# Two-stage weight hand-over between images, warm-up matmuls before the second convolution, and a half-by-half range reduction of the last chunk

A Trainium2 kernel in raw Bass, reviewed for correctness before it was run.

## The reference

~~~python
import numpy as np
import jax
import jax.numpy as jnp
def _softmax(x, axis=-1):
    return jax.nn.softmax(x, axis=axis)
def _gelu(x):
    return jax.nn.gelu(x, approximate=True)
def _silu(x):
    return jax.nn.silu(x)
def _sigmoid(x):
    return jax.nn.sigmoid(x)
def _layernorm(x, axis=-1, eps=1e-5):
    m = jnp.mean(x, axis=axis, keepdims=True)
    v = jnp.var(x, axis=axis, keepdims=True)
    return (x - m) / jnp.sqrt(v + eps)
def _scatter_add(tgt, idx, src, axis=0):
    return tgt.at[idx].add(src)
def _segment_sum(src, seg, n):
    return jax.ops.segment_sum(src, seg, n)
kernel_name = 'mk_conv_preact_d2_conv_nchw16_3490d6'
def setup_inputs(seed: int = 0):
    np.random.seed(seed)
    _w = jnp.asarray
    def _rec_inputs():
        import jax
        import jax.numpy as jnp
        _gk = jax.random.key(seed)
        x = -7.109e-05 + 0.9999 * jax.random.normal(jax.random.fold_in(_gk, 1), (16, 16, 512, 512), jnp.float32)
        return x
    x = _rec_inputs()
    def _L0_conv_setup():
        import jax, jax.numpy as jnp
        import numpy as np
        B, C_IN, H, W = (16, 16, 512, 512)
        C_OUT, KH, KW = (16, 3, 3)
        N_EXPERTS = 3
        key = jax.random.key(seed)
        k1, k2, k3, k4 = jax.random.split(key, 4)
        x = jax.random.normal(k1, (B, C_IN, H, W), dtype=jnp.float32)
        fan_in = C_IN * KH * KW
        bound = np.sqrt(6.0 / fan_in)
        w_experts = jax.random.uniform(k2, (N_EXPERTS, C_OUT, C_IN, KH, KW), minval=-bound, maxval=bound, dtype=jnp.float32)
        bias = jnp.zeros((C_OUT,), dtype=jnp.float32)
        fc_bound = 1.0 / np.sqrt(C_IN)
        fc_w = jax.random.uniform(k3, (N_EXPERTS, C_IN), minval=-fc_bound, maxval=fc_bound, dtype=jnp.float32)
        fc_b = jnp.zeros((N_EXPERTS,), dtype=jnp.float32)
        return {'x': x, 'w_experts': w_experts, 'bias': bias, 'fc_w': fc_w, 'fc_b': fc_b}
    _L0_conv_all = _L0_conv_setup()
    _L0_conv_in = {k: v for k, v in _L0_conv_all.items() if k in ('w_experts', 'bias', 'fc_w', 'fc_b', )}
    del _L0_conv_all
    def _L1_conv_setup():
        import jax, jax.numpy as jnp
        from jax import lax
        import numpy as np
        ACTBIT = 8
        B, CIN, COUT, H, W, K = (32, 16, 16, 256, 256, 3)
        key = jax.random.key(seed)
        k1, k2, k3, k4 = jax.random.split(key, 4)
        x = jax.random.normal(k1, (B, CIN, H, W), dtype=jnp.float32)
        weight_int8 = jnp.round(jnp.clip(jax.random.normal(k2, (COUT, CIN, K, K)) * 40.0, -127.0, 127.0)).astype(jnp.float32)
        delta = jax.random.randint(k3, (COUT,), -8, -4).astype(jnp.float32)
        scale_weight = jnp.exp2(delta).astype(jnp.float32)
        bias = jax.random.normal(k4, (COUT,), dtype=jnp.float32)
        return {'x': x, 'weight_int8': weight_int8, 'scale_weight': scale_weight, 'bias': bias}
    _L1_conv_all = _L1_conv_setup()
    _L1_conv_in = {k: v for k, v in _L1_conv_all.items() if k in ('weight_int8', 'scale_weight', 'bias', )}
    del _L1_conv_all
    return {
        "x": x,
        "L0_conv_w_experts": _L0_conv_in["w_experts"],
        "L0_conv_bias": _L0_conv_in["bias"],
        "L0_conv_fc_w": _L0_conv_in["fc_w"],
        "L0_conv_fc_b": _L0_conv_in["fc_b"],
        "L1_conv_weight_int8": _L1_conv_in["weight_int8"],
        "L1_conv_scale_weight": _L1_conv_in["scale_weight"],
        "L1_conv_bias": _L1_conv_in["bias"],
    }
def reference(x, L0_conv_w_experts, L0_conv_bias, L0_conv_fc_w, L0_conv_fc_b, L1_conv_weight_int8, L1_conv_scale_weight, L1_conv_bias):
    import jax
    import jax.numpy as jnp
    def _L0_conv_ref(x, w_experts, bias, fc_w, fc_b):
        import jax, jax.numpy as jnp
        import numpy as np
        B, C_IN, H, W = (16, 16, 512, 512)
        C_OUT, KH, KW = (16, 3, 3)
        N_EXPERTS = 3
        pooled = x.mean(axis=(2, 3))
        routing = jax.nn.softmax(pooled @ fc_w.T + fc_b, axis=1)
        kernels = jnp.einsum('bn,noihw->boihw', routing, w_experts)
        xp = jnp.pad(x, ((0, 0), (0, 0), (1, 1), (1, 1)), mode='reflect')
        def conv_one(xi, ki):
            return jax.lax.conv_general_dilated(xi[None], ki, window_strides=(1, 1), padding='VALID', dimension_numbers=('NCHW', 'OIHW', 'NCHW'))[0]
        out = jax.vmap(conv_one)(xp, kernels)
        return out + bias[None, :, None, None]
    def _L1_conv_ref(x, weight_int8, scale_weight, bias):
        import jax, jax.numpy as jnp
        from jax import lax
        import numpy as np
        ACTBIT = 8
        B, CIN, COUT, H, W, K = (32, 16, 16, 256, 256, 3)
        n = 2.0 ** (ACTBIT - 1) - 1.0
        x_cl = jnp.transpose(x, (0, 2, 3, 1))
        scale_input = jnp.max(jnp.abs(x_cl)) / 2.0 ** (ACTBIT - 1)
        x_q = jnp.round(jnp.clip(x_cl / scale_input, -n, n))
        w_hwio = jnp.transpose(weight_int8, (2, 3, 1, 0))
        acc = lax.conv_general_dilated(x_q, w_hwio, window_strides=(1, 1), padding=((1, 1), (1, 1)), dimension_numbers=('NHWC', 'HWIO', 'NHWC'))
        out = acc * (scale_input * scale_weight) + bias
        return jnp.transpose(out, (0, 3, 1, 2))
    def _gn(v, G=8, eps=1e-5):
        B_, C_, H_, W_ = v.shape
        g = v.reshape(B_, G, C_ // G, H_, W_)
        m = jnp.mean(g, axis=(2, 3, 4), keepdims=True)
        s = jnp.var(g, axis=(2, 3, 4), keepdims=True)
        return ((g - m) / jnp.sqrt(s + eps)).reshape(v.shape)
    def _ln_c(v, eps=1e-6):
        m = jnp.mean(v, axis=1, keepdims=True)
        s = jnp.var(v, axis=1, keepdims=True)
        return (v - m) / jnp.sqrt(s + eps)
    def _ln_t(v, eps=1e-5):
        m = jnp.mean(v, axis=-1, keepdims=True)
        s = jnp.var(v, axis=-1, keepdims=True)
        return (v - m) / jnp.sqrt(s + eps)
    def _to_tokens(v):
        B_, C_, H_, W_ = v.shape
        return v.reshape(B_, C_, H_ * W_).transpose(0, 2, 1)
    def _from_tokens(t, like):
        B_, C_, H_, W_ = like.shape
        return t.transpose(0, 2, 1).reshape(B_, C_, H_, W_)
    x = x + _L0_conv_ref(_gn(x), L0_conv_w_experts, L0_conv_bias, L0_conv_fc_w, L0_conv_fc_b)
    x = x + _L1_conv_ref(_gn(x), L1_conv_weight_int8, L1_conv_scale_weight, L1_conv_bias)
    return x
_drawn_inputs = setup_inputs
def setup_inputs(seed=0):
    import zlib
    import numpy as np
    out = dict(_drawn_inputs(seed))
    spreads = {'L0_conv_bias': (0.0, 0.1), 'L0_conv_fc_b': (0.0, 0.1)}
    factors = {'L0_conv_fc_w': 60.795}
    for name, (base, spread) in spreads.items():
        noise = np.random.default_rng([zlib.crc32(name.encode()), seed]).standard_normal(out[name].shape)
        drawn = base * np.exp(spread * noise) if base else spread * noise
        out[name] = jnp.asarray(drawn.astype(out[name].dtype))
    for name, factor in factors.items():
        out[name] = (out[name] * factor).astype(out[name].dtype)
    return out
~~~

## The kernel before

This version passed the check below.

~~~python
import concourse.bass as bass
from concourse import mybir
from contextlib import ExitStack
B, C, H, W = 16, 16, 512, 512
E = 3
P = 128
R = P // C
Q = 4
KC = H // (R * Q)
N = B * KC
CW = Q * W
RING = 4
WP = W + 4
HALF = 2 * W
LEAD = 4
LEAD1 = 3
FETCH = 3
FETCH1 = 2
QMAX = 127.0
ROUND = 1.5 * 2 ** 23
AHEAD1 = 7
EPS = 1e-5
WCOLS = 6 * P
PER_PART = KC * CW
SETUP_LINKS = 1
COEF_LINKS = 19
AHEAD = 2
def conv_preact_pair(nc, x, w_experts, fc_w, columns, w_int8, consts, out):
    f32, f16, bf16 = mybir.dt.float32, mybir.dt.float16, mybir.dt.bfloat16
    ALU = mybir.AluOpType
    ACT = mybir.ActivationFunctionType
    AX = mybir.AxisListType.X
    x_rows = x.rearrange("b c (k q r) w -> b k q c r w", q=Q, r=R)
    out_rows = out.rearrange("b c (k q r) w -> b k q c r w", q=Q, r=R)
    mid = nc.dram_tensor("mid", [N - KC, P, CW], f32).ap()
    with ExitStack() as ctx:
        def sb(name, shape, dt):
            return ctx.enter_context(nc.sbuf_tensor(name, shape, dt))
        def sem(name):
            return ctx.enter_context(nc.semaphore(name))
        def sems(name, n):
            return [sem(f"{name}{i}") for i in range(n)]
        xs = sb("xs", [P, KC, CW], f32)
        hl = sb("hl", [P, 2, RING * Q, WP], f16)
        near = sb("near", [96, RING * Q, WP], f16)
        y = sb("y", [P, 2, CW], f32)
        q16 = hl[:, 0, :, :].bitcast(bf16)
        qnear = near[:, :, :].bitcast(bf16)
        we = sb("we", [P, E, WCOLS], f32)
        w32 = sb("w32", [P, WCOLS], f32)
        w16both = sb("w16both", [P, 2 * WCOLS], f16)
        w16, w16low = w16both[:, 0:WCOLS], w16both[:, WCOLS:]
        next16 = sb("next16", [P, 2 * WCOLS], f16)
        next16high, next16low = next16[:, 0:WCOLS], next16[:, WCOLS:]
        w8 = sb("w8", [P, WCOLS], bf16)
        zeros = sb("zeros", [C, WP], bf16)
        cst = sb("cst", [P, 4 * P + 32], f32)
        avg_group, avg_channel, ones_r, ident = (cst[:, i * P:(i + 1) * P] for i in range(4))
        pick = cst[:, 4 * P:4 * P + 32]
        ones_row = sb("ones_row", [1, P], f32)
        ones16 = sb("ones16", [P, 2, Q, 2], f16)
        minus_half = sb("minus_half", [P, B], f32)
        fcw = sb("fcw", [P, E], f32)
        cols = sb("cols", [P, E + 3], f32)
        fcb, bias0, bias1, scale_w = cols[:, 0:E], cols[:, E:E + 1], cols[:, E + 1:E + 2], cols[:, E + 2:E + 3]
        bias01 = sb("bias01", [P, 1], f32)
        bn = sb("bn", [P, KC * Q, 6], f32)
        st = sb("st", [P, 2], f32)
        g3 = sb("g3", [P, 3], f32)
        var = sb("var", [P, 1], f32)
        rstd = sb("rstd", [P, 1], f32)
        std = sb("std", [P, 1], f32)
        pooled = sb("pooled", [P, 1], f32)
        shift = sb("shift", [P, 1], f32)
        shift32 = sb("shift32", [32, 1], f32)
        vote = sb("vote", [P, E], f32)
        logit = sb("logit", [P, E], f32)
        top = sb("top", [P, 1], f32)
        expo = sb("expo", [P, E], f32)
        esum = sb("esum", [P, 1], f32)
        route = sb("route", [P, E], f32)
        y_bias = sb("y_bias", [P, 1], f32)
        sq_bias = sb("sq_bias", [P, 1], f32)
        sums = sb("sums", [P, 2 * KC], f32)
        squares = sb("squares", [P, 2 * KC], f32)
        maxs = sb("maxs", [P, N], f32)
        mins = sb("mins", [P, N], f32)
        tot = sb("tot", [P, 4, B], f32)
        grp = sb("grp", [P, 2, B], f32)
        tmp = sb("tmp", [P, 3, B], f32)
        rstd1 = sb("rstd1", [P, B], f32)
        q_scale = sb("q_scale", [P, B], f32)
        q_bias = sb("q_bias", [P, B], f32)
        peak = sb("peak", [P, 1], f32)
        peak0 = sb("peak0", [1, 1], f32)
        in_scale = sb("in_scale", [P, 1], f32)
        inv_scale = sb("inv_scale", [P, 1], f32)
        out_scale = sb("out_scale", [P, 1], f32)
        acc = ctx.enter_context(nc.psum_tensor("acc", [P, Q * W], f32))
        small = ctx.enter_context(nc.psum_tensor("small", [P, W], f32))
        consts_in = sem("consts_in")
        experts_in = sem("experts_in")
        x_in = sems("x_in", RING)
        near_in = sems("near_in", RING)
        mid_out = sems("mid_out", 2)
        high_done = sem("high_done")
        low_done = sem("low_done")
        pads_done = sem("pads_done")
        half_done = sem("half_done")
        conv_done = sem("conv_done")
        y_done = sem("y_done")
        range_done = sem("range_done")
        setup_done = sem("setup_done")
        bn_done = sem("bn_done")
        link_done = sem("link_done")
        stats_ready = sem("stats_ready")
        groups_ready = sem("groups_ready")
        var_ready = sem("var_ready")
        rstd_ready = sem("rstd_ready")
        votes_ready = sem("votes_ready")
        logits_ready = sem("logits_ready")
        logit_top = sem("logit_top")
        exp_ready = sem("exp_ready")
        w32_ready = sem("w32_ready")
        shift_ready = sem("shift_ready")
        w16_ready = sem("w16_ready")
        bias_ready = sem("bias_ready")
        quant_ready = sem("quant_ready")
        mid_in = sems("mid_in", RING)
        qnear_in = sems("qnear_in", RING)
        out_sent = sems("out_sent", RING)
        scaled_done = sem("scaled_done")
        clipped_done = sem("clipped_done")
        q16_done = sem("q16_done")
        q_half_done = sem("q_half_done")
        out_done = sem("out_done")
        near_parts = [3, 2, 2, 3]
        def fetch_near(sp, ring_of, dest, u, first, last, n_copies, done, edge):
            b0, d0 = u * Q, u * Q
            for g in range(n_copies):
                src = ring_of[g % 2]
                above, below = dest[32 * g:32 * g + C], dest[32 * g + C:32 * g + 2 * C]
                own = []
                if u == 0:
                    own.append((above[:, d0 + 1:d0 + Q, :], src[R - 1:P:R, b0:b0 + Q - 1, :]))
                    if not first:
                        own.append((above[:, d0:d0 + 1, :], src[R - 1:P:R, RING * Q - 1:RING * Q, :]))
                    elif edge is None:
                        own.append((above[:, d0:d0 + 1, :], src[1:P:R, b0:b0 + 1, :]))
                    else:
                        own.append((above[:, d0, :], edge))
                else:
                    own.append((above[:, d0:d0 + Q, :], src[R - 1:P:R, b0 - 1:b0 + Q - 1, :]))
                if u == RING - 1:
                    own.append((below[:, d0:d0 + Q - 1, :], src[0:P:R, b0 + 1:b0 + Q, :]))
                    if not last:
                        own.append((below[:, d0 + Q - 1:d0 + Q, :], src[0:P:R, 0:1, :]))
                    elif edge is None:
                        own.append((below[:, d0 + Q - 1:d0 + Q, :], src[R - 2:P:R, b0 + Q - 1:b0 + Q, :]))
                    else:
                        own.append((below[:, d0 + Q - 1, :], edge))
                else:
                    own.append((below[:, d0:d0 + Q, :], src[0:P:R, b0 + 1:b0 + Q + 1, :]))
                assert len(own) == near_parts[u]
                for to, of in own:
                    sp.dma_start(to, of).then_inc(done[u], 16)
        hl_parts = [hl[:, 0], hl[:, 1]]
        def blocks(t):
            return t.rearrange("p (q w) -> p q w", q=Q)
        with nc.Block() as block:
            @block.sync
            def _(sp):
                for to, of in ((w32[:], w_int8), (cst[:], consts), (fcw[:], fc_w), (cols[:], columns)):
                    sp.dma_start(to, of).then_inc(consts_in, 16)
                def load_x(b, k, u, group):
                    sp.wait_ge(x_in[u], 16 * Q * (group + 1))
                    for q in range(Q):
                        sp.dma_start(xs[:, k, q * W:(q + 1) * W], x_rows[b, k, q]).then_inc(x_in[u], 16)
                for u in range(RING):
                    sp.sem_inc(x_in[u], 16 * Q)
                for u in range(2):
                    sp.sem_inc(mid_out[u], 16)
                with sp.Fori(0, KC // RING) as j:
                    for u in range(RING):
                        load_x(0, j * RING + u, u, j)
                sp.dma_start(we[:], w_experts).then_inc(experts_in, 16)
                def fetch(b, j, u, first, last):
                    n = b * KC + j * RING + u
                    sp.wait_ge(pads_done, n + (1 if last else 2))
                    fetch_near(sp, hl_parts, near, u, first, last, 3, near_in, None)
                for u in range(RING):
                    if u < FETCH:
                        fetch(0, 0, u, u == 0, False)
                    sp.wait_ge(low_done, u + 1)
                    load_x(1, u, u, KC // RING)
                def step(b, j, u, last_group, left):
                    n = b * KC + j * RING + u
                    if left > 0:
                        sp.wait_ge(y_done, 2 * n + 2 + AHEAD)
                        sp.dma_start(mid[n], y[:, u % 2, :]).then_inc(mid_out[u % 2], 16)
                    c = u + FETCH
                    if not last_group:
                        if left > 0:
                            sp.wait_ge(low_done, n + LEAD + 1)
                            load_x(b + 1, (j + 1) * RING + u, u, (b + 1) * (KC // RING) + j + 1)
                        fetch(b, j + c // RING, c % RING, False, False)
                    elif c == RING - 1:
                        fetch(b, j, c, False, True)
                    elif left > 0:
                        fetch(b + 1, 0, c - RING, c == RING, False)
                    if last_group and left > 1:
                        sp.wait_ge(low_done, n + LEAD + 1)
                        load_x(b + 2, u, u, (b + 2) * (KC // RING))
                def image(b, left):
                    with sp.Fori(0, KC // RING - 1) as j:
                        for u in range(RING):
                            step(b, j, u, False, left)
                    for u in range(RING):
                        step(b, KC // RING - 1, u, True, left)
                with sp.Fori(0, B - 2) as b:
                    image(b, 2)
                image(B - 2, 1)
                image(B - 1, 0)
                for u in range(2):
                    sp.wait_ge(mid_out[u], 16 * ((N - KC) // 2 + 1))
                def fetch_q(u, first, last, made):
                    sp.wait_ge(q16_done, made)
                    fetch_near(sp, [q16], qnear, u, first, last, 1, qnear_in, zeros[:, :])
                for u in range(FETCH1):
                    fetch_q(u, u == 0, False, u + 2 + AHEAD)
                def step1(b, late, j, u, last_group, last_image, loads):
                    n = b * KC + j * RING + (u + late * KC)
                    c = u + FETCH1
                    last = last_group and c == RING - 1
                    made = n + FETCH1 + (1 if last and last_image else 2) + AHEAD
                    if not (last_group and c >= RING):
                        fetch_q(c % RING, False, last, made)
                    elif not last_image:
                        fetch_q(c - RING, c == RING, False, made)
                    if loads:
                        groups, place = divmod(u + AHEAD1, RING)
                        sp.wait_ge(out_sent[place], 16 * Q * (b * (KC // RING) + j + (late * (KC // RING) + groups - KC // RING + 1)))
                        k = j * RING + u + AHEAD1
                        sp.dma_start(xs[:, k % KC if isinstance(k, int) else k, :],
                                     mid[b * KC + j * RING + (AHEAD1 + u + (late - 1) * KC)]).then_inc(mid_in[place], 16)
                    sp.wait_ge(out_done, 2 * n + 2 + AHEAD)
                    for q in range(Q):
                        sp.dma_start(out_rows[b, j * RING + u, q], xs[:, j * RING + u, q * W:(q + 1) * W]).then_inc(out_sent[u], 16)
                def image1(b, late, first_image, last_image):
                    with sp.Fori(0, KC // RING - 2) as j:
                        for u in range(RING):
                            step1(b, late, j, u, False, last_image, not first_image)
                    for j in range(KC // RING - 2, KC // RING):
                        for u in range(RING):
                            own = j * RING + u + AHEAD1 < KC
                            step1(b, late, j, u, j == KC // RING - 1, last_image, not first_image if own else not last_image)
                image1(B - 1, 1 - B, True, False)
                with sp.Fori(0, B - 2) as b:
                    image1(b, 1, False, False)
                image1(B - 2, 1, False, True)
                for u in range(RING):
                    sp.wait_ge(out_sent[u], 16 * Q * (N // RING))
            @block.gpsimd
            def _(pool):
                def pads(n, u):
                    pool.wait_ge(low_done, n + 1)
                    at = slice(u * Q, (u + 1) * Q)
                    inner = hl[:, :, at, 3:W + 1:W - 3]
                    nc.gpsimd.tensor_tensor(hl[:, :, at, 1:W + 3:W + 1], inner, ones16[:], ALU.mult).then_inc(pads_done, 1)
                def inverse_std(b):
                    pool.wait_ge(var_ready, b + 1)
                    nc.gpsimd.tensor_tensor(rstd[:], var[:], minus_half[:, 0:1], ALU.pow).then_inc(rstd_ready, 1)
                pool.wait_ge(setup_done, 1)
                inverse_std(0)
                for u in range(LEAD):
                    pads(u, u)
                with pool.Fori(0, B - 1) as b:
                    with pool.Fori(0, KC // RING - 1) as j:
                        for u in range(RING):
                            pads(b * KC + j * RING + u + LEAD, u)
                    inverse_std(b + 1)
                    for u in range(LEAD):
                        pads(b * KC + KC + u, u)
                with pool.Fori(0, KC // RING - 1) as j:
                    for u in range(RING):
                        pads((B - 1) * KC + j * RING + u + LEAD, u)
                pool.wait_ge(var_ready, B + 1)
                nc.gpsimd.tensor_tensor(rstd1[:], tmp[:, 0, :], minus_half[:], ALU.pow).then_inc(rstd_ready, 1)
            @block.scalar
            def _(act):
                def high(b, k, u):
                    nc.scalar.activation(hl[:, 0, u * Q:(u + 1) * Q, 2:W + 2], blocks(xs[:, k, :]), ACT.Copy,
                                         scale=rstd[:]).then_inc(high_done, 1)
                def evacuate(b, j, u, halves=(0, 1), stays=False):
                    n = b * KC + j * RING + u
                    for h in halves:
                        if h == 0 and not stays:
                            act.wait_ge(mid_out[u % 2], 16 * (b * (KC // 2) + j * (RING // 2) + u // 2 + 1))
                            act.wait_ge(range_done, n - 2 + 1 + AHEAD)
                        act.wait_ge(half_done, 2 * n + h + 1)
                        at = slice(h * HALF, (h + 1) * HALF)
                        to = xs[:, j * RING + u, at] if stays else y[:, u % 2, at]
                        nc.scalar.activation(to, acc[:, at], ACT.Identity, bias=y_bias[:],
                                             accum_out=sums[:, bass.ds(2 * (j * RING + u) + h, 1)])
                        nc.scalar.activation(acc[:, at], acc[:, at], ACT.Square, bias=sq_bias[:],
                                             accum_out=squares[:, bass.ds(2 * (j * RING + u) + h, 1)]).then_inc(y_done, 1)
                def exponentials(b):
                    act.wait_ge(logit_top, b + 1)
                    nc.scalar.activation(expo[:], logit[:], ACT.Exp, accum_out=esum[:]).then_inc(exp_ready, 1)
                act.sem_inc(y_done, AHEAD)
                act.wait_ge(rstd_ready, 1)
                high(0, 0, 0)
                high(0, 1, 1)
                exponentials(0)
                high(0, 2, 2)
                high(0, 3, 3)
                act.wait_ge(bias_ready, 1)
                def neighbour_fetched(b, j, u):
                    act.wait_ge(near_in[u], 16 * 3 * near_parts[u] * (b * (KC // RING) + j + 1))
                def image(b, last_image):
                    with act.Fori(0, KC // RING - 1) as j:
                        for u in range(RING):
                            evacuate(b, j, u, stays=last_image)
                            neighbour_fetched(b, j + (u + 1) // RING, (u + 1) % RING)
                            high(b, j * RING + u + LEAD, u)
                    j = KC // RING - 1
                    evacuate(b, j, 0, stays=last_image)
                    evacuate(b, j, 1, stays=last_image)
                    if not last_image:
                        act.wait_ge(rstd_ready, b + 2)
                        high(b + 1, 0, 0)
                        neighbour_fetched(b, j, 2)
                        high(b + 1, 1, 1)
                    evacuate(b, j, 2, (0,), last_image)
                    if not last_image:
                        exponentials(b + 1)
                    evacuate(b, j, 2, (1,), last_image)
                    if not last_image:
                        neighbour_fetched(b, j, 3)
                        high(b + 1, 2, 2)
                    evacuate(b, j, 3, stays=last_image)
                    if not last_image:
                        high(b + 1, 3, 3)
                        act.wait_ge(bias_ready, b + 2)
                with act.Fori(0, B - 1) as b:
                    image(b, False)
                image(B - 1, True)
                act.wait_ge(quant_ready, 1)
                def scaled(b, late, j, u):
                    n = b * KC + j * RING + (u + late * KC)
                    if late == 1:
                        act.wait_ge(mid_in[u], 16 * (b * (KC // RING) + j + 1))
                    act.wait_ge(q16_done, n - 2 + 1 + AHEAD)
                    nc.scalar.activation(y[:, u % 2, :], xs[:, j * RING + u, :], ACT.Identity,
                                         scale=q_scale[:, bass.ds(b, 1)], bias=q_bias[:, bass.ds(b, 1)]
                                         ).then_inc(scaled_done, 1)
                with act.Fori(0, KC // RING) as j:
                    for u in range(RING):
                        scaled(B - 1, 1 - B, j, u)
                with act.Fori(0, B - 1) as b:
                    with act.Fori(0, KC // RING) as j:
                        for u in range(RING):
                            scaled(b, 1, j, u)
            @block.tensor
            def _(pe):
                def conv(b, j, u, halves=(0, 1)):
                    n = b * KC + j * RING + u
                    for h in halves:
                        if u == 0 and h == 0:
                            pe.wait_ge(w16_ready, b + 1)
                        if h == 0:
                            pe.wait_ge(near_in[u], 16 * 3 * near_parts[u] * (b * (KC // RING) + j + 1))
                        pe.wait_ge(y_done, 2 * (n - 1) + h + 1 + AHEAD)
                        two = (2 * h, 2 * h + 1)
                        for dx in range(3):
                            cols_ = slice(1 + dx, 1 + dx + W)
                            for i, (w_, part) in enumerate(((w16, 0), (w16, 1), (w16low, 0))):
                                for q in two:
                                    nc.tensor.matmul(acc[:, q * W:(q + 1) * W], w_[:, dx * P:(dx + 1) * P],
                                                     hl[:, part, u * Q + q, cols_], start=(dx == 0 and i == 0), stop=False)
                        for dx in range(3):
                            for q in two:
                                last = nc.tensor.matmul(acc[:, q * W:(q + 1) * W], w16[0:96, (3 + dx) * P:(4 + dx) * P],
                                                        near[0:96, u * Q + q, 1 + dx:1 + dx + W], start=False, stop=(dx == 2))
                        last.then_inc(half_done, 1)
                def group_means(b):
                    pe.wait_ge(stats_ready, b + 1)
                    nc.tensor.matmul(small[:, 0:2], avg_group, st[:], start=True, stop=True)
                    nc.tensor.matmul(small[:, 2:3], avg_channel, st[:, 0:1], start=True, stop=True).then_inc(groups_ready, 1)
                def logits(b):
                    pe.wait_ge(votes_ready, b + 1)
                    nc.tensor.matmul(small[:, 4:4 + E], ones_r, vote[:], start=True, stop=True)
                    nc.tensor.matmul(small[0:32, 8:9], pick, shift[:], start=True, stop=True).then_inc(logits_ready, 1)
                def shifts(b):
                    pe.wait_ge(w32_ready, b + 1)
                    for dx in range(3):
                        nc.tensor.matmul(small[:, 10:11], w32[:, dx * P:(dx + 1) * P], shift[:], start=(dx == 0), stop=False)
                    for dx in range(3):
                        last = nc.tensor.matmul(small[:, 10:11], w32[0:32, (3 + dx) * P:(4 + dx) * P], shift32[:],
                                                start=False, stop=(dx == 2))
                    last.then_inc(shift_ready, 1)
                group_means(0)
                logits(0)
                shifts(0)
                def image(b, last_image):
                    with pe.Fori(0, KC // RING - 1) as j:
                        for u in range(RING):
                            conv(b, j, u)
                    j = KC // RING - 1
                    conv(b, j, 0)
                    conv(b, j, 1)
                    if not last_image:
                        group_means(b + 1)
                    conv(b, j, 2, (0,))
                    if not last_image:
                        logits(b + 1)
                    conv(b, j, 2, (1,))
                    conv(b, j, 3, (0,))
                    if not last_image:
                        shifts(b + 1)
                    conv(b, j, 3, (1,))
                with pe.Fori(0, B - 1) as b:
                    image(b, False)
                image(B - 1, True)
                pe.wait_ge(stats_ready, B + 1)
                nc.tensor.matmul(small[:, 0:2 * B], avg_group, grp[:, :, :].rearrange("p a b -> p (a b)"), start=True, stop=True
                                 ).then_inc(groups_ready, 1)
                pe.wait_ge(stats_ready, B + 2)
                nc.tensor.matmul(small[0:1, P:2 * P], peak[:], ident, start=True, stop=True).then_inc(groups_ready, 1)
                pe.wait_ge(stats_ready, B + 3)
                nc.tensor.matmul(small[:, 2 * P:2 * P + 1], ones_row[:], peak0[:], start=True, stop=True).then_inc(groups_ready, 1)
                with pe.Fori(0, B) as b:
                    with pe.Fori(0, KC // RING) as j:
                        for u in range(RING):
                            n = b * KC + j * RING + u
                            pe.wait_ge(qnear_in[u], 16 * near_parts[u] * (b * (KC // RING) + j + 1))
                            for h in range(2):
                                pe.wait_ge(out_done, 2 * (n - 1) + h + 1 + AHEAD)
                                two = (2 * h, 2 * h + 1)
                                for dx in range(3):
                                    for q in two:
                                        nc.tensor.matmul(acc[:, q * W:(q + 1) * W], w8[:, dx * P:(dx + 1) * P],
                                                         q16[:, u * Q + q, 1 + dx:1 + dx + W], start=(dx == 0), stop=False)
                                for dx in range(3):
                                    for q in two:
                                        last = nc.tensor.matmul(acc[:, q * W:(q + 1) * W], w8[0:96, (3 + dx) * P:(4 + dx) * P],
                                                                qnear[0:96, u * Q + q, 1 + dx:1 + dx + W], start=False, stop=(dx == 2))
                                last.then_inc(q_half_done, 1)
            @block.vector
            def _(dve):
                done = [0]
                def link(ins, base):
                    done[0] += 1
                    ins.then_inc(link_done, 1)
                    dve.wait_ge(link_done, base + done[0])
                def statistics(b, c, at, group):
                    dve.wait_ge(x_in[at], 16 * Q * (group + 2))
                    for q in range(Q):
                        last = nc.vector.bn_stats(bn[:, bass.ds(c * Q + q, 1), :].rearrange("p a s -> p (a s)"),
                                                  xs[:, c, q * W:(q + 1) * W])
                    last.then_inc(bn_done, 1)
                def sample_base(b):
                    done[0] = 0
                    return b * COEF_LINKS + SETUP_LINKS
                def means(b, base):
                    link(nc.vector.bn_aggr(st[:], bn[:, :, :].rearrange("p n s -> p (n s)")), base)
                    nc.vector.scalar_tensor_tensor(out=st[:, 1:2], in0=st[:, 0:1], scalar=st[:, 0:1], in1=st[:, 1:2],
                                                   op0=ALU.mult, op1=ALU.add).then_inc(stats_ready, 1)
                def normaliser(b, base):
                    dve.wait_ge(groups_ready, b + 1)
                    link(nc.vector.tensor_copy(g3[:], small[:, 0:3]), base)
                    link(nc.vector.scalar_tensor_tensor(out=var[:], in0=g3[:, 0:1], scalar=g3[:, 0:1], in1=g3[:, 1:2],
                                                        op0=ALU.mult, op1=ALU.subtract), base)
                    nc.vector.tensor_scalar(var[:], var[:], -1.0, EPS, ALU.mult, ALU.add).then_inc(var_ready, 1)
                    dve.wait_ge(rstd_ready, b + 1)
                    link(nc.vector.reciprocal(std[:], rstd[:]), base)
                    link(nc.vector.tensor_scalar(pooled[:], g3[:, 2:3], g3[:, 0:1], rstd[:], ALU.subtract, ALU.mult), base)
                    link(nc.vector.tensor_tensor(shift[:], g3[:, 0:1], rstd[:], ALU.mult), base)
                    nc.vector.tensor_scalar(vote[:], fcw[:], pooled[:], None, ALU.mult).then_inc(votes_ready, 1)
                def routing_top(b, base):
                    dve.wait_ge(logits_ready, b + 1)
                    link(nc.vector.tensor_copy(shift32[:], small[0:32, 8:9]), base)
                    link(nc.vector.tensor_tensor(logit[:], small[:, 4:4 + E], fcb, ALU.add), base)
                    link(nc.vector.tensor_reduce(out=top[:], in_=logit[:], axis=AX, op=ALU.max), base)
                    nc.vector.tensor_scalar(logit[:], logit[:], top[:], None, ALU.subtract).then_inc(logit_top, 1)
                def routing(b, base):
                    dve.wait_ge(exp_ready, b + 1)
                    link(nc.vector.reciprocal(top[:], esum[:]), base)
                    link(nc.vector.tensor_scalar(route[:], expo[:], top[:], None, ALU.mult), base)
                    link(nc.vector.tensor_scalar(w32[:], we[:, 0, :], route[:, 0:1], None, ALU.mult), base)
                    for e in range(1, E):
                        last = nc.vector.scalar_tensor_tensor(out=w32[:], in0=we[:, e, :], scalar=route[:, e:e + 1], in1=w32[:],
                                                              op0=ALU.mult, op1=ALU.add)
                        if e < E - 1:
                            link(last, base)
                    last.then_inc(w32_ready, 1)
                def split_weights(b, base):
                    dve.wait_ge(shift_ready, b + 1)
                    link(nc.vector.scalar_tensor_tensor(out=w32[:, P:2 * P], in0=ident, scalar=std[:], in1=w32[:, P:2 * P],
                                                        op0=ALU.mult, op1=ALU.add), base)
                    link(nc.vector.tensor_copy(next16high, w32[:]), base)
                    link(nc.vector.tensor_tensor(next16low, w32[:], next16high, ALU.subtract), base)
                    link(nc.vector.tensor_copy(next16[64:96, 3 * P:WCOLS], next16[64:96, WCOLS + 3 * P:]), base)
                def switch_weights(b):
                    if not isinstance(b, int):
                        dve.wait_ge(half_done, 2 * KC * b)
                    nc.vector.tensor_copy(w16both[:], next16[:]).then_inc(w16_ready, 1)
                def totals(b):
                    dve.wait_ge(y_done, 2 * KC * (b + 1) + AHEAD)
                    nc.vector.tensor_reduce(out=tot[:, 0, bass.ds(b, 1)], in_=sums[:], axis=AX, op=ALU.add)
                    nc.vector.tensor_reduce(out=tot[:, 1, bass.ds(b, 1)], in_=squares[:], axis=AX, op=ALU.add)
                def biases(b, base):
                    link(nc.vector.tensor_scalar(y_bias[:], small[:, 10:11], -1.0, bias01[:], ALU.mult, ALU.add), base)
                    link(nc.vector.tensor_scalar(sq_bias[:], small[:, 10:11], -1.0, bias0, ALU.mult, ALU.add), base)
                    nc.vector.sem_inc(bias_ready, 1)
                    assert done[0] == COEF_LINKS, done
                def low(n, k, u):
                    dve.wait_ge(high_done, n + 1)
                    at = slice(u * Q, (u + 1) * Q)
                    nc.vector.scalar_tensor_tensor(out=hl[:, 1, at, 2:W + 2], in0=blocks(xs[:, k, :]), scalar=rstd[:],
                                                   in1=hl[:, 0, at, 2:W + 2], op0=ALU.mult, op1=ALU.subtract
                                                   ).then_inc(low_done, 1)
                def value_max(n, src):
                    dve.wait_ge(y_done, 2 * n + 2 + AHEAD)
                    nc.vector.tensor_reduce(out=maxs[:, bass.ds(n, 1)], in_=src, axis=AX, op=ALU.max)
                def value_min(n, src):
                    nc.vector.tensor_reduce(out=mins[:, bass.ds(n, 1)], in_=src, axis=AX, op=ALU.min
                                            ).then_inc(range_done, 1)
                def value_range(n, src):
                    value_max(n, src)
                    value_min(n, src)
                dve.sem_inc(range_done, AHEAD)
                nc.vector.memset(minus_half[:], -0.5)
                nc.vector.memset(ones_row[:], 1.0)
                nc.vector.memset(ones16[:], 1.0)
                nc.vector.memset(zeros[:], 0.0)
                nc.vector.memset(hl[:, :, :, 0:WP:WP - 1], 0.0)
                dve.wait_ge(consts_in, 16 * 4)
                nc.vector.tensor_tensor(bias01[:], bias0, bias1, ALU.add)
                link(nc.vector.tensor_copy(w8[:], w32[:]), 0)
                nc.vector.sem_inc(setup_done, 1)
                with dve.Fori(0, KC // RING) as j:
                    for u in range(RING):
                        statistics(0, j * RING + u, u, j)
                base = sample_base(0)
                dve.wait_ge(bn_done, KC)
                means(0, base)
                normaliser(0, base)
                low(0, 0, 0)
                routing_top(0, base)
                low(1, 1, 1)
                dve.wait_ge(experts_in, 16)
                routing(0, base)
                split_weights(0, base)
                switch_weights(0)
                low(2, 2, 2)
                low(3, 3, 3)
                biases(0, base)
                def step(b, j, u, chunks, last_image):
                    n = b * KC + j * RING + u
                    src = xs[:, j * RING + u, :] if last_image else y[:, u % 2, :]
                    value_max(n, src)
                    low(n + LEAD, j * RING + u + LEAD, u)
                    value_min(n, src)
                    for c in chunks:
                        statistics(b + 1, j * RING + c, c % RING, (b + 1) * (KC // RING) + j + c // RING)
                def image(b, last_image):
                    for u, chunks in enumerate(((0,), (1, 2), (3,), (4, 5))):
                        step(b, 0, u, () if last_image else chunks, last_image)
                    with dve.Fori(1, KC // RING - 2) as j:
                        for u in range(RING):
                            step(b, j, u, () if last_image else (u + 2,), last_image)
                    for u, chunks in enumerate(((2,), (3, 4), (5,), (6,))):
                        step(b, KC // RING - 2, u, () if last_image else chunks, last_image)
                    j = KC // RING - 1
                    n = b * KC + j * RING
                    if last_image:
                        for u in range(RING):
                            value_range(n + u, xs[:, j * RING + u, :])
                        totals(b)
                        return
                    value_max(n, y[:, 0 % 2, :])
                    base = sample_base(b + 1)
                    statistics(b + 1, KC - 1, RING - 1, (b + 1) * (KC // RING) + j)
                    dve.wait_ge(bn_done, KC * (b + 2))
                    value_min(n, y[:, 0 % 2, :])
                    means(b + 1, base)
                    normaliser(b + 1, base)
                    value_max(n + 1, y[:, 1 % 2, :])
                    low(n + 4, 0, 0)
                    routing_top(b + 1, base)
                    value_min(n + 1, y[:, 1 % 2, :])
                    low(n + 5, 1, 1)
                    routing(b + 1, base)
                    split_weights(b + 1, base)
                    low(n + 6, 2, 2)
                    switch_weights(b + 1)
                    value_max(n + 2, y[:, 2 % 2, :])
                    totals(b)
                    biases(b + 1, base)
                    value_min(n + 2, y[:, 2 % 2, :])
                    low(n + 7, 3, 3)
                    value_range(n + 3, y[:, 3 % 2, :])
                with dve.Fori(0, B - 1) as b:
                    image(b, False)
                image(B - 1, True)
                base = sample_base(B)
                dve.wait_ge(range_done, N + AHEAD)
                link(nc.vector.tensor_reduce(out=tot[:, 2, :], in_=maxs[:, :].rearrange("p (b k) -> p b k", b=B), axis=AX, op=ALU.max), base)
                link(nc.vector.tensor_reduce(out=tot[:, 3, :], in_=mins[:, :].rearrange("p (b k) -> p b k", b=B), axis=AX, op=ALU.min), base)
                link(nc.vector.tensor_scalar(grp[:, 0, :], tot[:, 0, :], 1.0 / PER_PART, bias1, ALU.mult, ALU.subtract), base)
                link(nc.vector.tensor_scalar(grp[:, 1, :], tot[:, 1, :], 1.0 / PER_PART, None, ALU.mult), base)
                nc.vector.sem_inc(stats_ready, 1)
                dve.wait_ge(groups_ready, B + 1)
                link(nc.vector.tensor_copy(grp[:, :, :].rearrange("p a b -> p (a b)"), small[:, 0:2 * B]), base)
                link(nc.vector.tensor_tensor(tmp[:, 1, :], grp[:, 0, :], grp[:, 0, :], ALU.mult), base)
                link(nc.vector.tensor_tensor(tmp[:, 0, :], grp[:, 1, :], tmp[:, 1, :], ALU.subtract), base)
                link(nc.vector.tensor_scalar(tmp[:, 0, :], tmp[:, 0, :], EPS, None, ALU.add), base)
                nc.vector.sem_inc(var_ready, 1)
                link(nc.vector.tensor_scalar(grp[:, 0, :], grp[:, 0, :], bias1, None, ALU.add), base)
                link(nc.vector.tensor_tensor(tmp[:, 1, :], tot[:, 2, :], grp[:, 0, :], ALU.subtract), base)
                link(nc.vector.tensor_tensor(tmp[:, 2, :], grp[:, 0, :], tot[:, 3, :], ALU.subtract), base)
                link(nc.vector.tensor_tensor(tmp[:, 1, :], tmp[:, 1, :], tmp[:, 2, :], ALU.max), base)
                dve.wait_ge(rstd_ready, B + 1)
                link(nc.vector.tensor_tensor(tmp[:, 1, :], tmp[:, 1, :], rstd1[:], ALU.mult), base)
                link(nc.vector.tensor_reduce(out=peak[:], in_=tmp[:, 1, :], axis=AX, op=ALU.max), base)
                nc.vector.sem_inc(stats_ready, 1)
                dve.wait_ge(groups_ready, B + 2)
                link(nc.vector.tensor_reduce(out=peak0[:], in_=small[0:1, P:2 * P], axis=AX, op=ALU.max), base)
                nc.vector.sem_inc(stats_ready, 1)
                dve.wait_ge(groups_ready, B + 3)
                link(nc.vector.tensor_scalar(in_scale[:], small[:, 2 * P:2 * P + 1], 1.0 / 128.0, None, ALU.mult), base)
                link(nc.vector.reciprocal(inv_scale[:], in_scale[:]), base)
                link(nc.vector.tensor_tensor(out_scale[:], in_scale[:], scale_w, ALU.mult), base)
                link(nc.vector.tensor_scalar(q_scale[:], rstd1[:], inv_scale[:], None, ALU.mult), base)
                link(nc.vector.tensor_tensor(q_bias[:], grp[:, 0, :], q_scale[:], ALU.mult), base)
                link(nc.vector.tensor_scalar(q_bias[:], q_bias[:], -1.0, None, ALU.mult), base)
                nc.vector.memset(q16[:, :, 1:W + 3:W + 1], 0.0)
                dve.sem_inc(out_done, AHEAD)
                dve.sem_inc(q16_done, AHEAD)
                dve.sem_inc(quant_ready, 1)
                def integers(n, u):
                    dve.wait_ge(scaled_done, n + 1)
                    nc.vector.tensor_scalar(y[:, u % 2, :], y[:, u % 2, :], QMAX, ROUND, ALU.min, ALU.add).then_inc(clipped_done, 1)
                    dve.wait_ge(clipped_done, n + 1)
                    nc.vector.tensor_scalar(q16[:, u * Q:(u + 1) * Q, 2:W + 2], blocks(y[:, u % 2, :]), ROUND - QMAX, ROUND,
                                            ALU.max, ALU.subtract).then_inc(q16_done, 1)
                for u in range(LEAD1):
                    integers(u, u)
                def step1(b, j, u, more):
                    n = b * KC + j * RING + u
                    for h in range(2):
                        dve.wait_ge(q_half_done, 2 * n + h + 1)
                        at = slice(h * HALF, (h + 1) * HALF)
                        nc.vector.scalar_tensor_tensor(out=xs[:, j * RING + u, at], in0=acc[:, at], scalar=out_scale[:],
                                                       in1=xs[:, j * RING + u, at], op0=ALU.mult, op1=ALU.add
                                                       ).then_inc(out_done, 1)
                        if more and h == 0:
                            integers(n + LEAD1, (u + LEAD1) % RING)
                with dve.Fori(0, B - 1) as b:
                    with dve.Fori(0, KC // RING) as j:
                        for u in range(RING):
                            step1(b, j, u, True)
                with dve.Fori(0, KC // RING - 1) as j:
                    for u in range(RING):
                        step1(B - 1, j, u, True)
                for u in range(RING):
                    step1(B - 1, KC // RING - 1, u, u == 0)
def _banded(kernels, copies):
    import numpy as np
    lead = kernels.shape[:-4]
    own = np.zeros(lead + (C, R, 3, C, R), kernels.dtype)
    near = np.zeros(lead + (8, C, 3, C, R), kernels.dtype)
    taps = np.moveaxis(kernels, (-4, -3, -2, -1), (-1, -3, -4, -2))
    for ro in range(R):
        for dy in range(3):
            ri = ro + dy - 1
            if 0 <= ri < R:
                own[..., :, ri, :, :, ro] = taps[..., dy, :, :, :]
            else:
                for copy in range(copies):
                    near[..., 2 * copy + (ri > 0), :, :, :, ro] = taps[..., dy, :, :, :]
    own = own.reshape(lead + (P, 3 * P))
    near = near.reshape(lead + (P, 3 * P))
    return np.concatenate([own, near], axis=-1)
def kernel(x, L0_conv_w_experts, L0_conv_bias, L0_conv_fc_w, L0_conv_fc_b, L1_conv_weight_int8, L1_conv_scale_weight,
           L1_conv_bias):
    import numpy as np
    import concourse.bacc as bacc
    from concourse.bass_utils import run_bass_kernel_spmd
    f32 = np.float32
    part = np.arange(P)
    consts = np.zeros((P, 4 * P + 32), f32)
    consts[:, 0:P] = (part[:, None] // (2 * R) == part[None, :] // (2 * R)) / f32(2 * R)
    consts[:, P:2 * P] = (part[:, None] // R == part[None, :] // R) / f32(R)
    consts[:, 2 * P:3 * P] = f32(1.0 / R)
    consts[:, 3 * P:4 * P] = np.eye(P, dtype=f32)
    consts[:, 4 * P:] = (part[:, None] // R == np.arange(32)[None, :] % C) / f32(R)
    def per_channel(a):
        return np.repeat(np.asarray(a).reshape(C, -1), R, axis=0)
    experts = np.ascontiguousarray(np.moveaxis(_banded(np.asarray(L0_conv_w_experts), 3), 0, 1))
    columns = np.concatenate([np.tile(np.asarray(L0_conv_fc_b)[None, :], (P, 1)), per_channel(L0_conv_bias),
                              per_channel(L1_conv_bias), per_channel(L1_conv_scale_weight)], axis=1)
    arrays = {
        "x": np.asarray(x),
        "w_experts": experts,
        "fc_w": np.ascontiguousarray(per_channel(np.asarray(L0_conv_fc_w).T)),
        "columns": np.ascontiguousarray(columns),
        "w_int8": _banded(np.asarray(L1_conv_weight_int8), 1),
        "consts": consts,
    }
    nc = bacc.Bacc("TRN2", target_bir_lowering=False, num_devices=1, dynamic_dma_scratch_size=1024)
    given = {name: nc.dram_tensor(f"in_{name}", a.shape, mybir.dt.from_np(a.dtype), kind="ExternalInput").ap()
             for name, a in arrays.items()}
    out = nc.dram_tensor("out", (B, C, H, W), mybir.dt.float32, kind="ExternalOutput").ap()
    conv_preact_pair(nc, given["x"], given["w_experts"], given["fc_w"], given["columns"], given["w_int8"],
                     given["consts"], out)
    result = run_bass_kernel_spmd(nc, [{f"in_{name}": a for name, a in arrays.items()}], core_ids=[0])
    return result.results[0]["out"]
~~~

## The change

The change shortens three idle stretches of the tensor engine. The fp16 weights of the next image are now switched in two steps: the own-row columns as soon as the previous image's last own-row product is done, and the neighbour columns after its last half. A burst of 40 unused matmuls runs before the quantised convolution so that the array's clock is already released when the real work begins. The maximum and minimum of the very last chunk are taken half by half, so the first half is reduced while the second is still being evacuated, and the second half's result is merged through `last_range`.

~~~diff
--- before.py
+++ after.py
@@ -19,8 +19,9 @@
 QMAX = 127.0
 ROUND = 1.5 * 2 ** 23
 AHEAD1 = 7
 EPS = 1e-5
+WARM = 40
 WCOLS = 6 * P
 PER_PART = KC * CW
 SETUP_LINKS = 1
 COEF_LINKS = 19
@@ -51,8 +52,9 @@
         w16both = sb("w16both", [P, 2 * WCOLS], f16)
         w16, w16low = w16both[:, 0:WCOLS], w16both[:, WCOLS:]
         next16 = sb("next16", [P, 2 * WCOLS], f16)
         next16high, next16low = next16[:, 0:WCOLS], next16[:, WCOLS:]
+        w16parts, next16parts = (t[:, :].rearrange("p (a c) -> p a c", a=2) for t in (w16both, next16))
         w8 = sb("w8", [P, WCOLS], bf16)
         zeros = sb("zeros", [C, WP], bf16)
         cst = sb("cst", [P, 4 * P + 32], f32)
         avg_group, avg_channel, ones_r, ident = (cst[:, i * P:(i + 1) * P] for i in range(4))
@@ -84,8 +86,9 @@
         sums = sb("sums", [P, 2 * KC], f32)
         squares = sb("squares", [P, 2 * KC], f32)
         maxs = sb("maxs", [P, N], f32)
         mins = sb("mins", [P, N], f32)
+        last_range = sb("last_range", [P, 2], f32)
         tot = sb("tot", [P, 4, B], f32)
         grp = sb("grp", [P, 2, B], f32)
         tmp = sb("tmp", [P, 3, B], f32)
         rstd1 = sb("rstd1", [P, B], f32)
@@ -122,9 +125,11 @@
         logit_top = sem("logit_top")
         exp_ready = sem("exp_ready")
         w32_ready = sem("w32_ready")
         shift_ready = sem("shift_ready")
-        w16_ready = sem("w16_ready")
+        own_products = sem("own_products")
+        own_weights = sem("own_weights")
+        near_weights = sem("near_weights")
         bias_ready = sem("bias_ready")
         quant_ready = sem("quant_ready")
         mid_in = sems("mid_in", RING)
         qnear_in = sems("qnear_in", RING)
@@ -362,23 +367,27 @@
                         for u in range(RING):
                             scaled(b, 1, j, u)
             @block.tensor
             def _(pe):
-                def conv(b, j, u, halves=(0, 1)):
+                def conv(b, j, u, halves=(0, 1), last_half=None):
                     n = b * KC + j * RING + u
                     for h in halves:
                         if u == 0 and h == 0:
-                            pe.wait_ge(w16_ready, b + 1)
+                            pe.wait_ge(own_weights, b + 1)
                         if h == 0:
                             pe.wait_ge(near_in[u], 16 * 3 * near_parts[u] * (b * (KC // RING) + j + 1))
                         pe.wait_ge(y_done, 2 * (n - 1) + h + 1 + AHEAD)
                         two = (2 * h, 2 * h + 1)
                         for dx in range(3):
                             cols_ = slice(1 + dx, 1 + dx + W)
                             for i, (w_, part) in enumerate(((w16, 0), (w16, 1), (w16low, 0))):
                                 for q in two:
-                                    nc.tensor.matmul(acc[:, q * W:(q + 1) * W], w_[:, dx * P:(dx + 1) * P],
-                                                     hl[:, part, u * Q + q, cols_], start=(dx == 0 and i == 0), stop=False)
+                                    last = nc.tensor.matmul(acc[:, q * W:(q + 1) * W], w_[:, dx * P:(dx + 1) * P],
+                                                            hl[:, part, u * Q + q, cols_], start=(dx == 0 and i == 0), stop=False)
+                        if h == last_half:
+                            last.then_inc(own_products, 1)
+                        if u == 0 and h == 0:
+                            pe.wait_ge(near_weights, b + 1)
                         for dx in range(3):
                             for q in two:
                                 last = nc.tensor.matmul(acc[:, q * W:(q + 1) * W], w16[0:96, (3 + dx) * P:(4 + dx) * P],
                                                         near[0:96, u * Q + q, 1 + dx:1 + dx + W], start=False, stop=(dx == 2))
@@ -417,9 +426,9 @@
                     conv(b, j, 2, (1,))
                     conv(b, j, 3, (0,))
                     if not last_image:
                         shifts(b + 1)
-                    conv(b, j, 3, (1,))
+                    conv(b, j, 3, (1,), last_half=None if last_image else 1)
                 with pe.Fori(0, B - 1) as b:
                     image(b, False)
                 image(B - 1, True)
                 pe.wait_ge(stats_ready, B + 1)
@@ -428,8 +437,10 @@
                 pe.wait_ge(stats_ready, B + 2)
                 nc.tensor.matmul(small[0:1, P:2 * P], peak[:], ident, start=True, stop=True).then_inc(groups_ready, 1)
                 pe.wait_ge(stats_ready, B + 3)
                 nc.tensor.matmul(small[:, 2 * P:2 * P + 1], ones_row[:], peak0[:], start=True, stop=True).then_inc(groups_ready, 1)
+                for i in range(WARM):
+                    nc.tensor.matmul(acc[:, (i % Q) * W:(i % Q + 1) * W], w16[:, 0:P], w16[:, 0:W], start=True, stop=True)
                 with pe.Fori(0, B) as b:
                     with pe.Fori(0, KC // RING) as j:
                         for u in range(RING):
                             n = b * KC + j * RING + u
@@ -501,11 +512,15 @@
                     link(nc.vector.tensor_copy(next16high, w32[:]), base)
                     link(nc.vector.tensor_tensor(next16low, w32[:], next16high, ALU.subtract), base)
                     link(nc.vector.tensor_copy(next16[64:96, 3 * P:WCOLS], next16[64:96, WCOLS + 3 * P:]), base)
                 def switch_weights(b):
-                    if not isinstance(b, int):
+                    first = isinstance(b, int)
+                    if not first:
+                        dve.wait_ge(own_products, b)
+                    nc.vector.tensor_copy(w16parts[:, :, 0:3 * P], next16parts[:, :, 0:3 * P]).then_inc(own_weights, 1)
+                    if not first:
                         dve.wait_ge(half_done, 2 * KC * b)
-                    nc.vector.tensor_copy(w16both[:], next16[:]).then_inc(w16_ready, 1)
+                    nc.vector.tensor_copy(w16[:, 3 * P:WCOLS], next16high[:, 3 * P:WCOLS]).then_inc(near_weights, 1)
                 def totals(b):
                     dve.wait_ge(y_done, 2 * KC * (b + 1) + AHEAD)
                     nc.vector.tensor_reduce(out=tot[:, 0, bass.ds(b, 1)], in_=sums[:], axis=AX, op=ALU.add)
                     nc.vector.tensor_reduce(out=tot[:, 1, bass.ds(b, 1)], in_=squares[:], axis=AX, op=ALU.add)
@@ -574,10 +589,16 @@
                         step(b, KC // RING - 2, u, () if last_image else chunks, last_image)
                     j = KC // RING - 1
                     n = b * KC + j * RING
                     if last_image:
-                        for u in range(RING):
+                        for u in range(RING - 1):
                             value_range(n + u, xs[:, j * RING + u, :])
+                        for h in range(2):
+                            src = xs[:, KC - 1, h * HALF:(h + 1) * HALF]
+                            greatest, least = (last_range[:, 0:1], last_range[:, 1:2]) if h else (maxs[:, N - 1:N], mins[:, N - 1:N])
+                            dve.wait_ge(y_done, 2 * N - 1 + h + AHEAD)
+                            nc.vector.tensor_reduce(out=greatest, in_=src, axis=AX, op=ALU.max)
+                            nc.vector.tensor_reduce(out=least, in_=src, axis=AX, op=ALU.min).then_inc(range_done, 1)
                         totals(b)
                         return
                     value_max(n, y[:, 0 % 2, :])
                     base = sample_base(b + 1)
@@ -604,11 +625,13 @@
                 with dve.Fori(0, B - 1) as b:
                     image(b, False)
                 image(B - 1, True)
                 base = sample_base(B)
-                dve.wait_ge(range_done, N + AHEAD)
+                dve.wait_ge(range_done, N + 1 + AHEAD)
                 link(nc.vector.tensor_reduce(out=tot[:, 2, :], in_=maxs[:, :].rearrange("p (b k) -> p b k", b=B), axis=AX, op=ALU.max), base)
                 link(nc.vector.tensor_reduce(out=tot[:, 3, :], in_=mins[:, :].rearrange("p (b k) -> p b k", b=B), axis=AX, op=ALU.min), base)
+                link(nc.vector.tensor_tensor(tot[:, 2, B - 1:B], tot[:, 2, B - 1:B], last_range[:, 0:1], ALU.max), base)
+                link(nc.vector.tensor_tensor(tot[:, 3, B - 1:B], tot[:, 3, B - 1:B], last_range[:, 1:2], ALU.min), base)
                 link(nc.vector.tensor_scalar(grp[:, 0, :], tot[:, 0, :], 1.0 / PER_PART, bias1, ALU.mult, ALU.subtract), base)
                 link(nc.vector.tensor_scalar(grp[:, 1, :], tot[:, 1, :], 1.0 / PER_PART, None, ALU.mult), base)
                 nc.vector.sem_inc(stats_ready, 1)
                 dve.wait_ge(groups_ready, B + 1)
~~~

## The check

The check is the build for the chip, then a run in the instruction-level simulator with its race detector on. The run must end, and the outputs must be finite and agree with the reference within bounds. The ways it can end:

A. it passes
B. a data race: two accesses to the same memory (SBUF, PSUM or DRAM) that nothing orders, a PSUM bank conflict among them
C. a semaphore race: a wait that different increments can meet, or an increment or clear that is not ordered with a wait and can change what the wait sees
D. deadlock or hang: instructions wait on each other for ever, whether the build finds the cycle, the simulator stops, or the run times out
E. NaN or inf turns up in an output or on the way
F. wrong values: finite, but they differ from the reference by more than the check allows
G. a read of memory that was never written or still holds another tile's data, or an access out of bounds
H. the build refuses the kernel: no space, an operand or instruction that the hardware rules do not allow, or a check of the builder such as low-precision accumulation
I. the chip stops the program with an error

## The review, before the run

The weight hand-over carries the most risk.

**Own columns of `w16both`.** DVE writes them with `tensor_copy(w16parts[:, :, 0:3 * P], ...)`, which is columns 0–383 and 768–1151. PE reads them as `w_[:, dx * P:(dx + 1) * P]` from `w16` and `w16low`, which is exactly those ranges.
- Write after read: DVE does `wait_ge(own_products, b)`. The increment sits on the last own-row matmul (dx=2, i=2, second q) of `conv(b, j, 3, (1,), last_half=...)`, and matmuls complete in order.
- Counts: one increment per non-last image makes 15. The waits are 1 to 15, because `switch_weights(b + 1)` passes the image number. The increment is outside the inner `Fori` and inside the outer one.
- Read after write: PE waits `own_weights >= b + 1`, and 16 increments meet waits up to 16.

**Neighbour columns.** While DVE writes the own columns, PE may still read `w16[0:96, (3 + dx) * P:...]`, columns 384–767. These lie between the two written blocks, so the bytes are disjoint. Only a detector using bounding spans would object. The earlier version already ran `pads`, which spans both parts of `hl`, beside PE reads of other ring slots, and it passed.
- The neighbour copy waits `half_done >= 2 * KC * b`, every half of the previous image. PE waits `near_weights >= b + 1` between the own and neighbour products of u=0, h=0.
- `w16low[:, 3 * P:]` is now never written. The low neighbour weights travel in partitions 64–95 of `next16high`, and no matmul reads that region of `w16low`.

**Deadlock.** DVE already waited on `half_done` at this point, and `own_products` precedes that count, so no new upstream need appears. PE's mid-group wait needs only a copy whose own wait concerns the previous image. `link_done` is unaffected: `COEF_LINKS` is still 19.

**`next16`.** The last `link` in `split_weights` orders its writes before both copies. Both copies precede the next image's writes on the same in-order engine.

**Warm-up matmuls.** They write all four banks of `acc`. PE has passed `stats_ready >= B + 3`. DVE raises that only after `totals(B - 1)` waited for y_done 514, the final value, so every ScalarE read and in-place Square on `acc` has finished.
- DVE next reads `acc` after `q_half_done`, which the warm-up does not raise.
- Real groups begin with `start=(dx == 0)` in each bank, so the leftovers are overwritten in PE order.
- The operands `w16[:, 0:P]` and `w16[:, 0:W]` are written on all 128 partitions, finite, and within 768 columns. The output is 512 fp32 columns, one bank.

**Last chunk range.** With N=256 the waits are 2N−1+h+2 = 513 and 514. After the first half of chunk 255, y_done is 2+510+1 = 513, which matches. DVE reads columns 0–1023 of `xs[:, 15]` while ScalarE writes 1024–2047.
- `range_done` totals 2+255+2 = 259, and the wait is `N + 1 + AHEAD` = 259. ScalarE skips its `range_done` wait when `stays` holds, so the extra count misleads nobody.
- Both columns of `last_range` are written at h=1 and covered by that wait. The two merges touch only `tot[:, 2/3, B - 1:B]`, each under `link`, before `tmp` uses them. The links after `sample_base(B)` have no count assertion.

**Space.** SBUF comes to about 226 KB of 229,376 bytes per partition, the 1 KB scratch aside, and `last_range` adds 8 bytes before padding. Net two more semaphores leaves roughly 54, under the 256 on the core, of which some are reserved.

**Numerics.** Weights and extrema are the same values as before.

**Least trusted place.** This is the overlap of the strided own-column copy with PE's neighbour reads, which rests on exact footprints. Worked out by columns, they never meet.

Chances: A 92%, B 3%, C 1%, D 1%, E 0.5%, F 1%, G 0.5%, H 0.8%, I 0.2%.

Forecast: A

## The result

The version passed the check.

## Which parts matter

Each of these was run through the same check:

- the change without its part at lines 379 to 421 (from `nc.tensor.matmul(acc[:, q * W:(q + 1) * W], w_[:, dx * P:(dx + 1) * P]`) of the kernel before: failed with a data race ("RaceCondition: Single-core race (core 0) / READ(w16both) without proper synchronization with prior op WRITE(w16both) which is DVE instruction #97, but this READ is only synchronized with DVE instructions through #96. / Prior Instruction I-5020 : DVE TensorCopy out=[dt.float16@w16both_set+384:[[1536, 128], [1, 384]]] in=[dt.float16@next16_set+384:[[1536, 128], [1, 384]]]  update:S[near_weights]++1")

## Why

**Neighbour weights, read after write.** This is the only place where a run with a part left out decides.
- PE now starts an image once `own_weights` allows it. The neighbour products are held by `pe.wait_ge(near_weights, b + 1)`, placed between the two product groups of u=0, h=0.
- Without the part at lines 379 to 421, the `own_weights` wait stays but this wait goes. That run failed with a data race: the read of `w16both` was "only synchronized with DVE instructions through #96", and the unsynchronised write is the copy that carries `S[near_weights]++1`.
- The numbers can be counted from the code, starting at one and leaving out waits and bare increments. Setup has 7 instructions, `bn_stats` 64, `means` 2, `normaliser` 7, the first `low` 1, `routing_top` 4, the second `low` 1, `routing` 5 and `split_weights` 4, which makes 95. The own copy is then #96 and the neighbour copy #97, both from `switch_weights(0)`.
- The race therefore appears at the first hand-over.

**Own columns, write after read.** DVE runs `dve.wait_ge(own_products, b)` before overwriting columns 0–383 and 768–1151.
- The increment is on the last own-row matmul of `conv(b, j, 3, (1,), ...)`, once per non-last image. That gives 15 increments for waits of 1 to 15.
- The same left-out part also removed this increment, but the race was reported first, so that run says nothing about it. Without the increment alone, DVE's first wait on `own_products` would never be met, and PE would later wait on `own_weights` for ever (not run).

**Own copy beside neighbour reads.** After `own_products`, PE may still read columns 384–767 while DVE writes on both sides of them. Nothing orders these accesses and nothing needs to, since the bytes are disjoint. The passing run shows the detector accepts this, although the copy's outer span encloses the columns being read.

**Neighbour columns, write after read.** The second copy waits `half_done` at `2 * KC * b`, which is 32 halves per finished image. A count taken before the final half would let it overwrite weights still in use (not run).

**`next16` reused.** PE's shift matmuls for the next image come after convolutions that waited for both copies of the current one. `split_weights` writes `next16` only after `shift_ready`, so both reads of the old contents have completed.

**Warm-up matmuls on `acc`.** PE has passed `stats_ready` at `B + 3`. DVE raises that only after `totals(B - 1)` waited for `y_done` = 2·16·16 + 2 = 514, the final count, so ScalarE has finished with `acc`. The real groups start with `start=(dx == 0)` in each bank and overwrite the leftovers. Placing the burst before the `stats_ready` wait at `B + 1` would lose this cover (not run).

**Last chunk in halves.** The waits are 513 and 514. After the first half of chunk 255, `y_done` is 2 + 510 + 1 = 513. `range_done` ends at 2 + 255 + 2 = 259, and the wait is `N + 1 + AHEAD` = 259. Left at `N + AHEAD`, that wait could pass before the reductions into `last_range` had finished, and the merges would then rest on the two linked reductions that stand between (not run). The merges touch only column `B - 1` of rows 2 and 3 of `tot`.

**Not settled.** No separate run tested `own_products`, the `half_done` wait, the warm-up burst or the new `range_done` count. The pass and the arithmetic carry those. No timing is shown.

## On a chip

No chip run is shown, so neither the result on silicon nor any gain in speed is settled. The Trainium skill's TensorE page says that PE can pull weight loads ahead of matmuls in flight, and nothing shown tests how that meets the new mid-group wait on `near_weights`.

## The review in hindsight

The forecast was right. The deciding step was to split `w16both` by columns and give each block its own pair of waits. The sentence "PE waits `near_weights >= b + 1` between the own and neighbour products of u=0, h=0" names the wait whose removal, together with the rest of its part, produced a data race on that copy.

The place given the least trust, the strided copy beside PE's neighbour reads, was closed on exact footprints and on the earlier `pads` pattern. The pass confirms it for the simulator's race detector.

One argument was thinner than the code allows. For `next16` the review relies on "the same in-order engine". The Vector engine page warns that program order alone does not make a same-engine read after write safe, and it does not say whether order on one queue settles a write after read. The stronger reason is the chain from both copies through `own_weights` and `near_weights` to PE, then through `shift_ready` back to `split_weights`. The conclusion was still correct.

## What to carry to other kernels

When one hand-over semaphore is split in two, list which bytes each new copy writes, and check that every reader waits for the copy that wrote its bytes. Here, taking out the reader's side of the split, with its wait on the second semaphore, gave a race at the first hand-over. When a reduction is cut into more pieces, recount every increment and raise the final wait to match.
